# A change to a kernel

A Trainium2 kernel in Tile. Each change is traced through the code before it is run; then its result is given, and at the end why.

## The inputs

From the reference program:

~~~python
kernel_name = 'mk_sandwich_d2_jaxref_r4_e142e5'
~~~

The reference program's inputs, by name, type and shape:

~~~text
L0_attn_x: float32 [4, 1024, 256]
L0_attn_Wq: float32 [256, 256]
L0_attn_Wk: float32 [256, 256]
L0_attn_Wv: float32 [256, 256]
L0_attn_proj: float32 [256, 64]
L0_ffn_gate_w: float32 [8, 256]
L0_ffn_w_gate: float32 [8, 256, 352]
L0_ffn_w_up: float32 [8, 256, 352]
L0_ffn_w_down: float32 [8, 352, 256]
L0_ffn_sw_gate: float32 [256, 704]
L0_ffn_sw_up: float32 [256, 704]
L0_ffn_sw_down: float32 [704, 256]
L1_attn_Wq: float32 [256, 1024]
L1_attn_Wk: float32 [256, 1024]
L1_attn_Wv: float32 [256, 1024]
L1_attn_Wo: float32 [1024, 256]
L1_ffn_ln1_g: float32 [256]
L1_ffn_ln1_b: float32 [256]
L1_ffn_Wqkv: float32 [256, 768]
L1_ffn_Wproj: float32 [256, 256]
L1_ffn_ln2_g: float32 [256]
L1_ffn_ln2_b: float32 [256]
L1_ffn_Wgate: float32 [256, 8]
L1_ffn_W1: float32 [8, 256, 1024]
L1_ffn_b1: float32 [8, 1024]
L1_ffn_W2: float32 [8, 1024, 256]
L1_ffn_b2: float32 [8, 256]
~~~

## The kernel

This version passes the check below. Parts that the changes do not touch are left out, as marked.

~~~python
import math
from contextlib import ExitStack
import concourse.bass as bass
import concourse.tile as tile
from concourse import mybir
from concourse._compat import with_exitstack
from concourse.masks import make_causal_mask, make_identity, make_upper_triangular
F32 = mybir.dt.float32
BF16 = mybir.dt.bfloat16
I32 = mybir.dt.int32
AF = mybir.ActivationFunctionType
ALU = mybir.AluOpType
ENGINES = {mybir.EngineType.PE, mybir.EngineType.DVE, mybir.EngineType.Activation}
AX = mybir.AxisListType
PSUM = bass.MemoryType.PSUM
DRAM = bass.MemoryType.DRAM
P = 128
D = 256
NC = D // P
B = 4
L = 1024
TPB = L // P
# ... lines 23 to 29 left out
H3, HD3 = 16, 64
# ... lines 31 to 35 left out
MASK = -(2.0**100)
def chunks(width):
    return [(i, min(P, width - i * P)) for i in range((width + P - 1) // P)]
class Ctx:
    def __init__(self, ctx, tc):
        self.tc, self.nc = tc, tc.nc
        nc = tc.nc
        self.const = ctx.enter_context(tc.tile_pool(name="const", bufs=1))
        self.small = ctx.enter_context(tc.tile_pool(name="small", bufs=3))
        self.turn = 0
        self.ident = self.const.tile([P, P], F32, name="ident")
        make_identity(nc, self.ident)
        self.mask = self.const.tile([P, P], F32, name="causal")
        make_causal_mask(nc, self.mask, MASK)
        self.ident16 = self.const.tile([P, P], BF16, name="ident16")
        nc.vector.tensor_copy(self.ident16, self.ident)
        self.mask16 = self.const.tile([P, P], BF16, name="causal16")
        nc.vector.tensor_copy(self.mask16, self.mask)
        self.mhalf = self.const.tile([P, TPB], F32, name="mhalf")
        nc.gpsimd.memset(self.mhalf, -0.5)
        self.rev = self.const.tile([P, TPB, E], F32, name="rev")
        for e in range(E):
            nc.gpsimd.memset(self.rev[:, :, e : e + 1], float(E - e))
    def open_psum(self, ctx, name, banks=0):
        self.banks = banks
        self.psum = ctx.enter_context(self.tc.tile_pool(name=name, bufs=2, space=PSUM, reuse_waits="tile"))
    def big(self, name):
        return self.psum.tile([P, 1024], F32, tag="big", name=name)
    def bank(self, name):
        return self.psum.tile([P, 512], F32, tag="bank", name=name, bufs=self.banks)
    def tr(self, name):
        if self.banks:
            return self.bank(name)
        return self.psum.tile([P, 512], F32, tag="tr", name=name)
    def acc(self, name):
        if self.banks:
            return self.bank(name)
        return self.psum.tile([P, 512], F32, tag="acc", name=name)
    def copy(self, out, in_):
        self.turn ^= 1
        if self.turn:
            self.nc.vector.tensor_copy(out, in_)
        else:
            self.nc.scalar.copy(out, in_)
    def stats(self, rows, kept=""):
        nc, n = self.nc, len(rows)
        st = self.small.tile([P, TPB, 6], F32, tag="st", name="st")
        bufs = 8 if kept else 3
        mv = self.small.tile([P, TPB, 2], F32, tag="mv" + kept, name="mv", bufs=bufs)
        ve = self.small.tile([P, TPB], F32, tag="ve", name="ve")
        rstd = self.small.tile([P, TPB], F32, tag="rstd" + kept, name="rstd", bufs=bufs)
# ... lines 87 to 97 left out
    def add_normalised(self, x, rows, pool):
        nc, n = self.nc, len(rows)
        mv, rstd = self.stats(rows)
        shift = self.small.tile([P, TPB], F32, tag="shift", name="shift")
# ... lines 102 to 110 left out
    def transposed(self, out, rows, affine=None):
        nc = self.nc
        for c in range(NC):
            for j in range(0, len(rows), 4):
                n = min(4, len(rows) - j)
                ps = self.tr("ps_t")
                for k in range(n):
                    nc.tensor.transpose(
                        ps[:, k * P : (k + 1) * P],
                        rows[j + k][:, c * P : (c + 1) * P],
                        self.ident,
                    )
                to = out[:, c, j * P : (j + n) * P]
                if affine is None:
                    self.copy(to, ps[:, : n * P])
# ... lines 126 to 141 left out
    def router(self, ps):
        lg = self.small.tile([P, TPB, E], F32, tag="lg", name="lg")
        self.nc.vector.tensor_copy(lg.rearrange("p a e -> p (a e)"), ps[:, : TPB * E])
        return self.softmax(lg)
    def softmax(self, lg):
        nc, small = self.nc, self.small
        m = small.tile([P, TPB], F32, tag="lgm", name="lgm")
        nc.vector.tensor_reduce(m, lg, AX.X, ALU.max)
        nc.vector.tensor_tensor(lg, lg, self.wide(m), ALU.subtract)
        sc = small.tile([P, TPB, E], F32, tag="sc", name="sc")
        nc.scalar.activation(sc, lg, AF.Exp)
        s = small.tile([P, TPB], F32, tag="lgs", name="lgs")
        nc.vector.tensor_reduce(s, sc, AX.X, ALU.add)
        nc.vector.reciprocal(s, s)
        nc.vector.tensor_tensor(sc, sc, self.wide(s), ALU.mult)
        return sc
    @staticmethod
    def wide(a):
        return a.unsqueeze(2).to_broadcast([P, TPB, E])
    def top(self, sc):
        nc, small = self.nc, self.small
        m = small.tile([P, TPB], F32, tag="topm", name="topm")
        nc.vector.tensor_reduce(m, sc, AX.X, ALU.max)
        eq = small.tile([P, TPB, E], F32, tag="topeq", name="topeq")
        nc.vector.tensor_tensor(eq, sc, self.wide(m), ALU.is_equal)
        nc.vector.tensor_tensor(eq, eq, self.rev, ALU.mult)
        r = small.tile([P, TPB], F32, tag="topr", name="topr")
        nc.vector.tensor_reduce(r, eq, AX.X, ALU.max)
        oh = small.tile([P, TPB, E], F32, tag="oh", name="oh", bufs=6)
        nc.vector.tensor_tensor(oh, self.rev, self.wide(r), ALU.is_equal)
        return oh
    def top2(self, sc):
        first = self.top(sc)
        rest = self.small.tile([P, TPB, E], F32, tag="rest", name="rest")
# ... lines 176 to 185 left out
class LinearAttention:
    def __init__(self, k, pool, Wq, Wk, WvT, proj):
        nc = k.nc
        self.k, self.pool = k, pool
        wq = per_chunk(nc, pool, Wq, "l0_wq", tag="xn", bufs=2)
        wk = per_chunk(nc, pool, Wk, "l0_wk", tag="xn", bufs=2)
        pr = per_chunk(nc, pool, proj, "l0_proj")
        self.wvT = per_chunk(nc, pool, WvT, "l0_wvT")
        self.m = []
        for w, name in ((wq, "l0_mq"), (wk, "l0_mk")):
            m = pool.tile([P, NC, PF], F32, name=name)
            ps = k.acc("ps_m")
            for c in range(NC):
                for ec in range(NC):
                    nc.tensor.matmul(
                        ps[:, c * PF : (c + 1) * PF],
                        w[:, ec, c * P : (c + 1) * P],
                        pr[:, ec, :],
                        start=(ec == 0),
                        stop=(ec == NC - 1),
                    )
            k.copy(m.rearrange("p c f -> p (c f)"), ps[:, : NC * PF])
            self.m.append(m)
# ... lines 209 to 215 left out
    def batch(self, x, b):
# ... lines 217 to 226 left out
        ps = k.big("ps_q")
# ... lines 228 to 235 left out
        ps = k.acc("ps_k")
# ... lines 237 to 244 left out
        ps = k.acc("ps_kx")
# ... lines 246 to 253 left out
        k.copy(kxT.rearrange("p c f -> p (c f)"), ps[:, : NC * PF])
        kv = pool.tile([PF, D + 1], F32, tag="kv", name="kv", bufs=2)
        nc.gpsimd.memset(kv[:, D : D + 1], 1.0)
        ps = k.acc("ps_kv")
# ... lines 258 to 262 left out
        k.copy(kv[:, :D], ps[:PF, :D])
        y = xn
        for j in range(TPB):
# ... lines 266 to 269 left out
            z = k.small.tile([P, 1], F32, tag="z", name="z")
            nc.vector.tensor_scalar(z, ps[:, D : D + 1], 1e-8, None, ALU.add)
            nc.vector.reciprocal(z, z)
            nc.scalar.activation(y[:, j, :], ps[:, :D], AF.Copy, scale=z)
        k.add_normalised(rows, [y[:, j, :] for j in range(TPB)], pool)
class SwigluMoe:
    GROUP = 4
    WIDE = 2 * P
# ... lines 278 to 281 left out
    def __init__(self, k, ctx, gateT, w_gate, w_up, w_down, sw_gate, sw_up, sw_down):
# ... lines 283 to 287 left out
        dram = ctx.enter_context(tc.tile_pool(name="moe_slots", bufs=1, space=DRAM))
        self.rows_in = dram.tile([NT * P + 1, D], F32, name="moe_in")
        self.slots_out = dram.tile([self.BLOCKS * self.WIDE, D], F32, name="moe_out")
# ... lines 291 to 316 left out
        self.part = numbers("part", [1], [[0, 1]], mult=1)
        self.column = numbers("column", [P], [[1, P]])
        self.token = numbers("token", [NT], [[P, NT]], base=-n, mult=1)
        self.before = pool.tile([P, E, E], F32, name="moe_before")
# ... lines 321 to 338 left out
    def route(self, x, b):
        k, nc, pool = self.k, self.k.nc, self.pool
        at = slice(b * TPB, (b + 1) * TPB)
# ... lines 342 to 355 left out
        ps = k.tr("ps_logits")
# ... lines 357 to 359 left out
        mask = k.small.tile([P, TPB, E], F32, tag="mask", name="mask", bufs=2)
        nc.vector.tensor_tensor(mask, first, second, ALU.add)
        comb = k.small.tile([P, TPB, E], F32, tag="comb", name="comb", bufs=2)
        nc.vector.tensor_tensor(comb, mask, sc, ALU.mult)
        s = k.small.tile([P, TPB], F32, tag="combs", name="combs")
        nc.vector.tensor_reduce(s, comb, AX.X, ALU.add)
        nc.vector.tensor_scalar(s, s, 1e-20, None, ALU.add)
        nc.vector.reciprocal(s, s)
        nc.vector.tensor_tensor(comb, comb, k.wide(s), ALU.mult)
        nc.vector.tensor_scalar(comb, comb, ROUTE_SCALE, None, ALU.mult)
        m2 = mask.rearrange("p a e -> p (a e)")
        ps = k.tr("ps_count")
# ... lines 372 to 374 left out
        before = k.small.tile([P, TPB, E], F32, tag="before", name="before", bufs=2)
# ... lines 376 to 384 left out
        count = k.small.tile([P, TPB, E], F32, tag="count", name="count", bufs=2)
# ... lines 386 to 389 left out
        t = k.small.tile([P, TPB, E], F32, tag="pick", name="pick", bufs=2)
        for i, oh in enumerate((first, second)):
            nc.gpsimd.tensor_copy(self.hot[:, at, i, :], oh)
            for out, values in ((self.rank, count), (self.weight, comb)):
                nc.vector.tensor_tensor(t, values, oh, ALU.mult)
                nc.vector.tensor_reduce(out[:, at, i], t, AX.X, ALU.add)
    def place(self):
# ... lines 397 to 408 left out
        def rows(a, m):
            return a.unsqueeze(1).to_broadcast([P, m, a.shape[1]])
        over = tt(
            new(E, n), self.seen.unsqueeze(2).to_broadcast([P, E, n]), self.full, ALU.is_gt
# ... lines 413 to 417 left out
        for i, out in enumerate(self.rows):
            each, at = (F2, (i - 1) * P) if i else (P, 0)
            row = new(nb)
            nc.vector.tensor_scalar(row, expert, float(each), float(at), ALU.mult, ALU.add)
            nc.vector.tensor_scalar(out, row, self.part, None, ALU.add)
# ... lines 423 to 427 left out
        slot = summed(tt(new(2 * NT, E), hot, rows(first, 2 * NT), ALU.mult))
# ... lines 429 to 437 left out
        ps = k.acc("ps_src")
# ... lines 439 to 448 left out
    def swiglu(self, xT, cols, wg, wu):
# ... lines 450 to 452 left out
        for f, n in chunks(F2):
            ps = k.big("ps_gu")
            for half, w in ((0, wg), (1, wu)):
                for c in range(NC):
                    nc.tensor.matmul(
                        ps[:n, half * 512 : half * 512 + W],
# ... lines 459 to 468 left out
        ps = k.acc("ps_y")
# ... lines 470 to 477 left out
    def always(self, b):
        k, nc = self.k, self.k.nc
        for g0 in range(0, TPB, self.GROUP):
            for h, (wg, wu, wd) in enumerate(self.shared):
                hT = self.swiglu(self.xT[b], slice(g0 * P, (g0 + self.GROUP) * P), wg, wu)
                for t0 in range(0, self.GROUP, 2):
# ... lines 484 to 486 left out
                    if h == 0:
                        k.copy(y, ps)
# ... lines 489 to 506 left out
    def chosen(self, j):
        k, nc, pool = self.k, self.k.nc, self.work
        at = slice(j * self.WIDE, (j + 1) * self.WIDE)
        wg, wu, wd = self.got.pop(j)
# ... lines 511 to 518 left out
        xT = self.pool.tile([P, NC, L], F32, tag="moe_xT", name="moe_xTb", bufs=self.KEPT)
        ps = k.tr("ps_xin")
        for c in range(NC):
            for t in range(2):
                nc.tensor.transpose(
                    ps[:, (2 * c + t) * P : (2 * c + t + 1) * P],
                    xin[:, t, c * P : (c + 1) * P], k.ident,
                )
        k.copy(xT[:, :, : self.WIDE], ps.rearrange("p (c t) -> p c t", c=NC))
        hT = self.swiglu(xT, slice(0, self.WIDE), wg, wu)
        ps = self.down(hT, 0, wd)
        y = pool.tile([P, 2, D], F32, tag="moe_yb", name="moe_yb", bufs=2)
        k.copy(y.rearrange("p t d -> p (t d)"), ps)
        nc.scalar.dma_start(self.slots_out[at, :].rearrange("(s p) d -> p s d", p=P), y)
    def combine(self, x, b):
        k, nc, pool = self.k, self.k.nc, self.work
        for n0 in range(b * TPB, (b + 1) * TPB, self.GROUP):
            tiles = range(n0, n0 + self.GROUP)
            got = self.pool.tile([P, TPB, D], F32, tag="moe_xn", name="moe_got", bufs=2)
            for n in tiles:
                for i in range(2):
                    t = got[:, 2 * (n - n0) + i, :]
                    nc.gpsimd.indirect_dma_start(
                        out=t, out_offset=None, in_=self.slots_out,
                        in_offset=bass.IndirectOffsetOnAxis(ap=self.dest[:, n, i : i + 1], axis=0),
                    )
                    y = self.y[:, n, :]
                    nc.vector.scalar_tensor_tensor(
                        y, t, self.weight[:, n, i : i + 1], y, ALU.mult, ALU.add
                    )
            k.add_normalised([x[:, n, :] for n in tiles], [self.y[:, n, :] for n in tiles], pool)
    def run(self, x):
        with self.k.tc.tile_pool(name="moe_work", bufs=1, reuse_waits="tile") as pool:
            self.work, self.got = pool, {}
            self.route(x, B - 1)
            self.place()
            self.always(B - 2)
            for j in range(self.BLOCKS):
                self.chosen(j)
                if j + self.AHEAD < self.BLOCKS:
                    self.fetch(j + self.AHEAD)
            self.always(B - 1)
            for b in range(B):
                self.combine(x, b)
# ... lines 563 to 569 stand in the diff
        self.wk = per_chunk(nc, pool, Wk, "l1_wk")
        self.wv = per_chunk(nc, pool, Wv, "l1_wv")
        self.wo = pool.tile([P, self.NP, D], F32, name="l1_wo")
        nc.sync.dma_start(self.wo, Wo.rearrange("(c p) n -> p c n", p=P))
        self.wide_mask = pool.tile([P, 512], F32, name="l1_mask")
        nc.vector.memset(self.wide_mask, 0.0)
        nc.vector.tensor_copy(self.wide_mask[:, 512 - P :], k.mask)
# ... lines 577 to 582 stand in the diff
        with self.k.tc.manual_schedule(engines=ENGINES):
            for j in range(TPB):
                self.measure(x, 0, j)
            for j in range(TPB):
                self.norm(x, 0, j)
                self.flip(0, j)
            for w in range(3):
                self.project(0, 0, w)
            self.scores(steps[0])
            for n, step in enumerate(steps):
# ... lines 593 to 599 stand in the diff
                        self.measure(x, b + 1, at)
                    if 0 <= at - 5 < TPB:
                        self.norm(x, b + 1, at - 5)
                    if 0 <= at - 7 < TPB:
                        self.flip(b + 1, at - 7)
                after = n // TPB + 1
                if 2 <= i < 5 and after < len(pairs):
                    self.project(*pairs[after], i - 2)
                if b > 0:
                    at = hp * TPB + i - 1
                    if 0 <= at < TPB:
# ... lines 611 to 619 stand in the diff
                    self.finish(B - 1, j)
                if j >= 2:
                    self.add(x, B - 1, j - 2, kept)
    def measure(self, x, b, j):
        if j == 0:
            self.xn[b] = self.pool.tile([P, TPB, D], F32, tag="xn", name="xn3", bufs=2)
            self.xT[b] = self.pool.tile([P, NC, L], F32, tag="xT", name="xT3", bufs=2)
        self.st[b, j] = self.k.stats([x[:, b * TPB + j, :]], "3")
    def norm(self, x, b, j):
        row = x[:, b * TPB + j, :]
        self.k.normalise(self.xn[b][:, j, :], row, self.st.pop((b, j)), 0)
    def flip(self, b, j):
        k, nc = self.k, self.k.nc
        ps = k.bank("ps_t")
        for c in range(NC):
            nc.tensor.transpose(
                ps[:, c * P : (c + 1) * P], self.xn[b][:, j, c * P : (c + 1) * P], k.ident
            )
        k.copy(
            self.xT[b][:, :, j * P : (j + 1) * P],
            ps[:, : NC * P].rearrange("p (c t) -> p c t", c=NC),
        )
    def project(self, b, hp, which):
        k, nc, pool, xT = self.k, self.k.nc, self.pool, self.xT[b]
        if which == 2:
            t = pool.tile([P, TPB, 2, HD3], F32, tag="v", name="v", bufs=2)
            for h in range(0, TPB, 4):
                ps = k.bank("ps_v")
                for j in range(4):
                    for c in range(NC):
                        nc.tensor.matmul(
                            ps[:, j * P : (j + 1) * P], xT[:, c, (h + j) * P : (h + j + 1) * P],
                            self.wv[:, c, hp * P : (hp + 1) * P],
                            start=(c == 0), stop=(c == NC - 1),
                        )
                k.copy(t[:, h : h + 4].rearrange("p j a d -> p (j a d)"), ps)
            self.v[b, hp] = t
            return
        w, name = ((self.wq, "qT"), (self.wk, "kT"))[which]
        t = pool.tile([P, L], F32, tag=name, name=name, bufs=2)
        for h in range(0, L, 512):
            ps = k.bank("ps_qk")
            for c in range(NC):
                nc.tensor.matmul(
                    ps, w[:, c, hp * P : (hp + 1) * P], xT[:, c, h : h + 512],
                    start=(c == 0), stop=(c == NC - 1),
                )
            if which == 0:
                nc.scalar.activation(t[:, h : h + 512], ps, AF.Copy, scale=1.0 / math.sqrt(HD3))
            else:
                nc.vector.tensor_copy(t[:, h : h + 512], ps)
        self.qk[b, hp] = (*self.qk.get((b, hp), ()), t)
    def scores(self, step):
        k, nc, pool = self.k, self.k.nc, self.pool
        b, hp, i = step
        qT, kT = self.qk[b, hp]
        n = (i + 1) * P
        parts, nms = [], []
# ... lines 678 to 684 stand in the diff
                    ps[a][:, :w], qT[rows, i * P : (i + 1) * P], kT[rows, c : c + w],
                    start=True, stop=True,
                )
            nm = k.small.tile([P, 2], F32, tag="nm3", name="nm", bufs=6)
# ... lines 689 to 706 stand in the diff
            )
        sums = self.sums[b, hp, i // self.G]
        es = [pool.tile([P, L], F32, tag="e", name="e", bufs=4)[:, :n] for _ in range(2)]
        for c, w, ps, sign in parts:
            for a in range(2):
                nc.scalar.activation(
                    es[a][:, c : c + w], ps[a][:, :w], AF.Exp, bias=nm[:, a : a + 1], scale=sign,
                    accum_out=sums[:, i % self.G, a, c // 512 : c // 512 + 1],
                )
# ... lines 716 to 752 stand in the diff
        del self.e[step]
        eT, v = self.eT.pop(step), self.v[b, hp]
        if i % self.G == 0:
            self.o = k.psum.tile([P, 512], F32, tag="o", name="ps_o", bufs=1)
        at = i % self.G * P
        for t in range(i + 1):
            for a in range(2):
                nc.tensor.matmul(
                    self.o[a * HD3 : (a + 1) * HD3, at : at + P], v[:, t, a, :],
                    eT[a * (i + 1) + t],
                    start=(t == 0), stop=(t == i),
                )
        if i % self.G == self.G - 1:
            part = b, i // self.G
            if hp == 0:
# ... lines 768 to 774 stand in the diff
        at = j % self.G * P
        for hp in range(self.NP):
            nc.tensor.matmul(
                ps[:, :D], self.oT[b, j // self.G][:, hp, at : at + P], self.wo[:, hp, :],
                start=(hp == 0), stop=(hp == self.NP - 1),
            )
        row = self.xn[b][:, j, :]
        nc.vector.tensor_tensor(row, ps[:, :D], row, ALU.add)
        self.added[b, j] = k.stats([row], "3")
    def add(self, x, b, j, kept):
        k, nc, n = self.k, self.k.nc, b * TPB + j
        t = self.pool.tile([P, D], F32, tag="lnout", name="lnout", bufs=3)
        k.normalise(t, self.xn[b][:, j, :], self.added.pop((b, j)), 0)
        nc.gpsimd.tensor_tensor(x[:, n, :], x[:, n, :], t, ALU.add)
        if j % 2:
            nc.sync.dma_start(kept[:, n - 1 : n + 1, :], x[:, n - 1 : n + 1, :])
class RopeBlock:
    SLOT = 32
    PER = P // SLOT
    NG = H4 // PER
    VW = HD4 + 1
    LEAD = 12
    BUSY = {mybir.EngineType.PE, mybir.EngineType.DVE, mybir.EngineType.Activation,
            mybir.EngineType.Pool}
    def __init__(self, k, ctx, keep, w):
        nc, tc = k.nc, k.tc
        self.k = k
        self.keep = keep
        self.affine1 = self.pair_of(w["ln1_g"], w["ln1_b"], "ln1")
        self.affine2 = self.pair_of(w["ln2_g"], w["ln2_b"], "ln2")
        self.wgate = per_chunk(nc, keep, w["Wgate"], "wgate")
        self.dest = keep.tile([P, NT, 2], I32, name="dest")
        self.gates = keep.tile([P, NT, 2], F32, name="gates")
        self.src = keep.tile([P, SLOTS // P], I32, name="src")
        dram = ctx.enter_context(tc.tile_pool(name="slots", bufs=1, space=DRAM))
        self.rows_in = dram.tile([NT * P + 1, D], F32, name="rows_in")
        self.slots_out = dram.tile([ROWS, D], F32, name="slots_out")
        pool = self.pool = ctx.enter_context(tc.tile_pool(name="rope", bufs=1, reuse_waits="tile"))
        self.psum = ctx.enter_context(tc.tile_pool(name="psum4", bufs=1, space=PSUM, reuse_waits="tile"))
        self.wqkv = per_chunk(nc, pool, w["Wqkv"], "wqkv")
        self.wproj = per_chunk(nc, pool, w["Wproj"], "wproj")
        self.cos = pool.tile([P, TPB, 4, HD4 // 2], F32, name="cos")
        self.sin = pool.tile([P, TPB, 4, HD4 // 2], F32, name="sin")
        nc.sync.dma_start(self.cos, w["cos"])
# ... lines 819 to 853 left out
        nc.sync.dma_start(
            self.rows_in[NT * P :, :].rearrange("p (h d) -> p h d", d=P),
            zero[:1].unsqueeze(1).to_broadcast([1, NC, P]),
        )
        nc.sync.dma_start(
            self.slots_out[:P, :].rearrange("p (h d) -> p h d", d=P),
            zero.unsqueeze(1).to_broadcast([P, NC, P]),
        )
        nc.gpsimd.memset(self.kpad[:, :, HD4 : HD4 + 1], 1.0)
        self.values = []
        for j in range(2):
            v = pool.tile([P, TPB, H4 * self.VW + self.SLOT - self.VW], F32, name=f"v4_{j}")
            nc.gpsimd.memset(v, 1.0)
            self.values.append(v)
        self.kT, self.qT, self.norm, self.nms, self.os = {}, {}, {}, {}, {}
# ... lines 869 to 876 left out
    def pair_of(self, g, b, name):
        out = []
        for src, s in ((g, "g"), (b, "b")):
            t = self.keep.tile([P, NC], F32, name=f"{name}_{s}")
            with self.k.nc.allow_non_contiguous_dma(reason="a vector over partitions"):
# ... lines 882 to 884 left out
    def bank(self, tag):
        if tag == "misc":
            self.turns += 1
            tag = self.spare[self.turns % len(self.spare)]
        bufs = {"main": 4, "exp": 3, "sums": 1}[tag]
        return self.psum.tile([P, 512], F32, tag=tag, name=f"ps_{tag}", bufs=bufs)
    def new(self, shape, name, bufs):
        return self.pool.tile([P, *shape], F32, tag=name, name=name, bufs=bufs)
    def run(self, x):
        self.x = x
        blocks = [(b, h) for b in range(B) for h in range(TPB // 4)]
        groups = [(b, h, g) for b, h in blocks for g in range(self.NG)]
        sets_a = [(*bhg, *s) for bhg in groups for s in self.maxima_of(*bhg[1:])]
        sets_b = [(*bhg, t) for bhg in groups for t in self.keys_of(bhg[1])]
        steps = []
        for n in range(len(sets_b) + self.LEAD):
            a = n if n < len(sets_a) else None
            q = n - self.LEAD if n >= self.LEAD else None
            steps += [(a, q, None)] if a is None or q is None else [(a, q, 0), (a, q, 1)]
        at_a, at_b = {}, {}
        for n, (a, q, _) in enumerate(steps):
            at_a[a] = at_b[q] = n
        self.queue(blocks, groups, sets_a, sets_b, at_a, at_b)
        with self.k.tc.manual_schedule(engines=self.BUSY):
# ... lines 909 to 912 left out
            for n, (a, q, half) in enumerate(steps):
                alone = half is None
                parts_a, parts_b = [], []
                if a is not None:
# ... lines 917 to 919 left out
                    heads = range(self.PER) if alone else (2 * half, 2 * half + 1)
                    parts_a = [self.open_a(s, r, "exp" if alone and r > 1 else "main")
                               for r in heads]
                if q is not None:
                    s = sets_b[q]
                    if half != 1:
                        self.must(("query", *s[:3]))
                        et = self.new([self.PER, 512], "et", 3)
                    heads = range(self.PER) if alone else (2 - 2 * half, 3 - 2 * half)
                    parts_b = [self.open_b(s, r, "main" if alone and r > 1 else "exp")
                               for r in heads]
                    if half != 1 and len(behind) > 1:
                        self.values_b(*behind.pop(0))
                    for r, ps in parts_b:
                        self.exp_b(s, et, r, ps)
                    if half != 0:
# ... lines 936 to 939 left out
                self.between(n, half)
# ... lines 941 to 944 left out
    class Task:
        def __init__(self, name, due, fn, bank, after, soonest):
            self.name, self.due, self.fn, self.bank = name, due, fn, bank
            self.after, self.soonest = after, soonest
    def queue(self, blocks, groups, sets_a, sets_b, at_a, at_b):
# ... lines 950 to 954 left out
        sums = {}
        for n, s in enumerate(sets_b):
            sums[s[:3]] = at_b.get(n + 2, at_b[len(sets_b) - 1] + 1)
        end = {bh: sums[(*bh, self.NG - 1)] for bh in blocks}
        def add(name, due, fn, *args, bank=True, after=(), soonest=-10**6):
            self.tasks[name] = self.Task(name, due, lambda: fn(*args), bank, after, soonest)
        def ago(name, order, n, back):
            return [(name, *order[n - back])] if n >= back else []
        tiles = [(b, 4 * h + j) for b, h in blocks for j in range(4)]
        pairs = [(b, i // 2) for b, i in tiles[::2]]
        free = [0, 0]
        for n, (b, i) in enumerate(tiles):
# ... lines 967 to 969 left out
            if n >= 4:
                apart = (begin - first[(*blocks[n // 4 - 1], 0)]) / 4
            d = begin - 1 - (3 - j) * max(6, min(12, apart))
            if j == 0:
                if n >= 12:
                    free[0] = end[blocks[n // 4 - 3]] + 1
                if n >= 16:
                    free[1] = end[blocks[n // 4 - 4][0], TPB // 4 - 1] + 1
                add(("stats", b, h), d - 28, self.stats_of, b, h, bank=False,
                    after=ago("rows", tiles, n, 5))
            add(("rows", b, i), d - 16, self.rows_of, b, i, bank=False,
# ... lines 981 to 987 left out
            add(("rotate", b, i), d - 7, self.rotate, b, i, bank=False,
                after=[("qkv1", b, i), *ago("pads", tiles, n, 1)])
            add(("pads", b, i), d - 5, self.pads, b, i, bank=False,
# ... lines 991 to 995 left out
        for n, bhg in enumerate(groups):
            s = last[bhg]
            add(("nms", *bhg), s + 1, self.gather, *bhg, bank=False,
                after=ago("query", groups, n, 1), soonest=s)
            add(("query", *bhg), s + 2, self.augment, *bhg, after=[("nms", *bhg)], soonest=s + 1)
            s = sums[bhg]
            add(("of", *bhg), s + 4, self.sums_of, *bhg, soonest=s + 2,
                after=ago("oT", pairs, n // 4 * 2 + 1, 2))
        for n, (b, u) in enumerate(pairs):
            h, j = divmod(u, 2)
            s = end[b, h] + 5 + 2 * j
            add(("oT", b, u), s + 1, self.turn_out, b, u,
                after=[("of", b, h, g) for g in range(self.NG)] + ago("proj", pairs, n, 2),
                soonest=s)
            add(("proj", b, u), s + 4, self.project, b, u, after=[("oT", b, u)], soonest=s + 2)
            for i in (2 * u, 2 * u + 1):
                add(("stats2", b, i), s + 6 + i % 2, self.stats2_of, b, i, bank=False,
                    after=[("proj", b, u)], soonest=s + 4)
            if j == 1:
                add(("rstd2", b, h), s + 8, self.rstd2_of, b, h, bank=False,
                    after=[("stats2", b, 4 * h + v) for v in range(4)], soonest=s + 5)
            s = end[b, h] + 15 + 4 * j
            for i in (2 * u, 2 * u + 1):
                sent = ago("t2T", pairs, n, 2)
                add(("t2", b, i), s + 2 + i % 2, self.t2_of, b, i, bank=False,
# ... lines 1021 to 1026 left out
        for b in range(B):
# ... lines 1028 to 1030 left out
            for n, (name, part, bank) in enumerate(self.routing(b)):
                name = ("route", b, *name)
                add(name, e + 2 * n + 2, part, bank=bank, after=before, soonest=e + 2 * n)
# ... lines 1034 to 1043 left out
    def drain(self, which):
        for t in sorted(self.tasks.values(), key=lambda t: t.due):
            if which(t) and t.name in self.tasks:
                self.one(t)
    def between(self, n, half):
        ways = [(False, 24), (True, -2)] if half == 0 else [(False, 24), (True, 24), (True, 8)]
        for bank, ahead in ways:
            can = [
                t for t in self.tasks.values()
                if t.bank == bank and t.soonest <= n and t.due <= n + ahead
# ... lines 1054 to 1062 left out
    def open_a(self, s, r, tag):
        b, h, g, i, c, w = s
        ps = self.bank(tag)
# ... lines 1066 to 1071 left out
    def max_a(self, s, r, ps):
        b, h, g, i, c, w = s
        nc = self.k.nc
        if (b, h, g) not in self.nms:
            self.nms[b, h, g] = self.new([h + 1, 4, self.PER], f"nm4{h}", 2)
        out, own = self.nms[b, h, g][:, c // 512, i % 4, r : r + 1], ps[:, :w]
        if c + w == (i + 1) * P:
            nc.vector.tensor_tensor_reduce(
                out=own, in0=own, in1=self.wide_mask[:, 512 - w :], scale=-1.0,
                scalar=-MASK, op0=ALU.add, op1=ALU.min, accum_out=out,
# ... lines 1082 to 1084 left out
    def gather(self, b, h, g):
        nc = self.k.nc
        nm = self.nms.pop((b, h, g))
        own = self.mpad.rearrange("p (i r) d -> p i r d", i=4)[:, :, :, HD4]
        if h == 0:
            nc.vector.tensor_copy(own, nm[:, 0])
        else:
            nc.vector.tensor_tensor(own, nm[:, 0], nm[:, 1], ALU.min)
    def augment(self, b, h, g):
        nc = self.k.nc
        pt = self.bank("misc")
        for j in range(4):
            nc.tensor.transpose(
                pt[:, j * P : (j + 1) * P],
                self.mpad[:, j * self.PER : (j + 1) * self.PER, :].rearrange("p r d -> p (r d)"),
                self.k.ident,
            )
        q = self.qT[b, h][:, g, :]
        nc.vector.tensor_tensor(q, q, pt, ALU.add)
# ... lines 1104 to 1106 left out
    def open_b(self, s, r, tag):
# ... lines 1108 to 1110 left out
        ps = self.bank(tag)[:, : 512 - off]
# ... lines 1112 to 1127 left out
    def values_b(self, s, et):
# ... lines 1129 to 1131 left out
        if t == first:
            self.sums = self.bank("sums")
        for r in range(self.PER):
            at = r * self.SLOT
            v0 = (g * self.PER + r) * self.VW
            self.k.nc.tensor.matmul(
                self.sums[at : at + self.SLOT, off:],
                self.values[b % 2][:, t, v0 : v0 + self.SLOT], et[:, r, off:],
                start=(t == first), stop=(t == last),
            )
        if t == last:
            o = self.os[b, h, g] = self.new([512], "os", 3)
            self.k.nc.scalar.copy(o, self.sums)
    def stats_of(self, b, h):
# ... lines 1146 to 1155 left out
        half = self.k.mhalf[:, :4]
        tt(t, var, self.eps, ALU.add)
        tt(r1, t, half, ALU.pow)
# ... lines 1159 to 1161 left out
        tt(r2, t, half, ALU.pow)
# ... lines 1163 to 1182 left out
    def turn_to(self, rows):
        ps = self.bank("misc")
        for c in range(NC):
            for j, row in enumerate(rows):
                to = (2 * c + j) * P
                self.k.nc.tensor.transpose(
                    ps[:, to : to + P], row[:, c * P : (c + 1) * P], self.k.ident
                )
        return ps
    def turn_rows(self, b, u):
        ps = self.turn_to([self.hs.pop((b, i)) for i in (2 * u, 2 * u + 1)])
        hT = self.hTs[b, u] = self.new([NC, 2 * P], "hT4", 2)
        self.affine_to(hT, ps, self.affine1)
    def qkv(self, b, i, a):
        nc = self.k.nc
        half = 3 * D // 2
# ... lines 1199 to 1202 left out
        ps = self.bank("misc")
        for c in range(NC):
            nc.tensor.matmul(
                ps[:, :half], hT[:, c, :], self.wqkv[:, c, a * half : (a + 1) * half],
                start=(c == 0), stop=(c == NC - 1),
            )
        nc.scalar.copy(to, ps[:, :half])
    def rotate(self, b, i):
        nc = self.k.nc
        qkv = self.rows.pop((b, i))
# ... lines 1213 to 1217 left out
        for s in range(2):
            nc.gpsimd.tensor_tensor(
                tb[:, :, :, s, :], qk[:, :, :, 1 - s, :],
                sin[:, :, s, :].unsqueeze(1).to_broadcast([P, H4, 2, h2]),
                ALU.mult,
            )
        nc.vector.tensor_tensor(
            ta, qkv[:, :, : 2 * HD4],
            self.cos[:, i].rearrange("p a d -> p (a d)").unsqueeze(1).to_broadcast([P, H4, 2 * HD4]),
            ALU.mult,
        )
        v = self.values[b % 2][:, i, : H4 * self.VW].rearrange("p (h d) -> p h d", h=H4)
        nc.gpsimd.tensor_copy(v[:, :, :HD4], qkv[:, :, 2 * HD4 :])
        self.turned[b, i] = ta, tb
    def pads(self, b, i):
        ta, tb = self.turned.pop((b, i))
# ... lines 1234 to 1238 left out
    def to_slots(self, b, i, a):
# ... lines 1240 to 1244 left out
        pt = self.bank("misc")
        for g in range(self.NG):
            nc.tensor.transpose(
                pt[:, g * P : (g + 1) * P],
                pad[:, g * self.PER : (g + 1) * self.PER, :].rearrange("p h d -> p (h d)"),
                self.k.ident,
            )
        out = to[key][:, :, i % 4 * P : (i % 4 + 1) * P]
        pt = pt.rearrange("p (g t) -> p g t", g=self.NG)
        nc.scalar.copy(out, pt)
    def sums_of(self, b, h, g):
        nc = self.k.nc
        ps = self.bank("misc")
        o = self.os.pop((b, h, g))
        for j in range(4):
            nc.tensor.transpose(
                ps[:, j * P : (j + 1) * P], o[:, j * P : (j + 1) * P], self.k.ident
# ... lines 1262 to 1264 left out
        nc.vector.reciprocal(r, o4[:, :, :, HD4])
        if g == 0:
            self.outs[b, h] = self.new([4, self.NG, self.PER, HD4], "o4", 1)
        nc.vector.tensor_tensor(
            self.outs[b, h][:, :, g], o4[:, :, :, :HD4],
            r.unsqueeze(3).to_broadcast([P, 4, self.PER, HD4]), ALU.mult,
        )
    def turn_out(self, b, u):
        o = self.outs[b, u // 2]
        ps = self.turn_to(
            [o[:, i].rearrange("p g r d -> p (g r d)") for i in (u % 2 * 2, u % 2 * 2 + 1)]
        )
        oT = self.oTs[b, u] = self.new([NC, 2, P], "oT4", 2)
        self.k.nc.scalar.copy(oT.rearrange("p c j t -> p (c j t)"), ps)
    def project(self, b, u):
        oT = self.oTs.pop((b, u))
        pp = self.bank("misc")
        for j in range(2):
            for c in range(NC):
                self.k.nc.tensor.matmul(
                    pp[:, j * D : (j + 1) * D], oT[:, c, j, :], self.wproj[:, c, :],
# ... lines 1286 to 1297 left out
    def rstd2_of(self, b, h):
        tt = self.k.nc.gpsimd.tensor_tensor
        mv = self.mv2.pop((b, h))
# ... lines 1301 to 1317 left out
        ps = self.turn_to([self.t2[b, i] for i in (2 * u, 2 * u + 1)])
        t = self.t2T[b, u] = self.new([NC, 2 * P], "t2T", 1)
        self.affine_to(t, ps, self.affine2)
    def logits_of(self, b, u):
# ... lines 1322 to 1324 left out
        xT = self.t2T.pop((b, u))
        ps = self.bank("misc")
# ... lines 1327 to 1335 left out
    def routing(self, b):
        k, nc, pool, small = self.k, self.k.nc, self.pool, self.k.small
        own = {}
        def scores():
            own["sc"] = k.softmax(self.lg.pop(b))
        def first():
            own["oh"] = [k.top(own["sc"])]
        def second():
            sc = own["sc"]
            rest = small.tile([P, TPB, E], F32, tag="rest", name="rest")
            nc.vector.scalar_tensor_tensor(rest, own["oh"][0], -2.0, sc, ALU.mult, ALU.add)
            own["oh"].append(k.top(rest))
        def mask():
            own["mask"] = small.tile([P, TPB, E], F32, tag="mask", name="mask", bufs=2)
            nc.vector.tensor_tensor(own["mask"], *own["oh"], ALU.add)
        def counts():
            m2 = own["mask"].rearrange("p a e -> p (a e)")
            ps = self.bank("misc")
# ... lines 1354 to 1358 left out
        def befores():
            both = own["both"]
            before = own["before"] = small.tile(
# ... lines 1362 to 1372 left out
        def slots():
            count = own["count"] = small.tile([P, TPB, E], F32, tag="count", name="count", bufs=2)
            nc.vector.tensor_tensor(count, own["both"][:, 0], own["before"], ALU.add)
            slot = own["slot"] = small.tile([P, TPB, E], F32, tag="slot", name="slot", bufs=2)
            nc.vector.tensor_tensor(slot, count, self.first, ALU.add)
        def choice(i):
            oh = own["oh"][i]
            t = small.tile([P, TPB, E], F32, tag="pick", name="pick", bufs=2)
            def pick(values, name):
                out = small.tile([P, TPB], F32, tag=name, name=name)
                nc.vector.tensor_tensor(t, values, oh, ALU.mult)
# ... lines 1384 to 1394 left out
        def sort():
            at = slice(b * TPB, (b + 1) * TPB)
# ... lines 1397 to 1399 left out
            tt(self.dest[:, at, 0], s0, s1, ALU.min)
            tt(self.dest[:, at, 1], s0, s1, ALU.max)
            tt(to[0], s0, s1, ALU.is_lt)
            tt(to[1], s0, s1, ALU.is_ge)
            for n, (a, c) in enumerate(((g0, g1), (g1, g0))):
                tt(to[2], to[0], a, ALU.mult)
                tt(to[3], to[1], c, ALU.mult)
                tt(self.gates[:, at, n], to[2], to[3], ALU.add)
# ... lines 1408 to 1413 left out
        def table(tiles):
            ps = self.bank("misc")
# ... lines 1416 to 1432 left out
        parts = [((name,), part, name == "counts") for name, part in parts]
# ... lines 1434 to 1438 left out
def gelu_experts(k, block, w, out, x, kept):
# ... lines 1440 to 1443 left out
    with ExitStack() as ctx:
        pool = ctx.enter_context(tc.tile_pool(name="experts", bufs=1, reuse_waits="tile"))
        b1 = pool.tile([P, E, nf], F32, name="b1")
        with nc.allow_non_contiguous_dma(reason="biases over partitions"):
            nc.sync.dma_start(b1, w["b1"].rearrange("e (f p) -> p e f", p=P))
        b2 = pool.tile([P, E, D], F32, name="b2")
        nc.sync.dma_start(
            b2.rearrange("p e d -> p (e d)"),
            w["b2"].rearrange("e d -> (e d)").partition_broadcast(P),
# ... lines 1453 to 1462 left out
        for e in range(E):
# ... lines 1464 to 1468 left out
            for s in range(nslot):
                at = e * nslot + s
                nc.gpsimd.indirect_dma_start(
                    out=xin[:, s, :], out_offset=None, in_=block.rows_in,
                    in_offset=bass.IndirectOffsetOnAxis(ap=block.src[:, at : at + 1], axis=0),
# ... lines 1474 to 1494 left out
                    )
                nc.vector.tensor_tensor(y[:, s, :], ps[:, :D], b2[:, e, :], ALU.add)
            if e == E - 1:
                for n in range(NT):
                    add_slot(n, 0, block.slots_out[: P + e * CAP, :])
            nc.scalar.dma_start(
                block.slots_out[P + e * CAP : P + (e + 1) * CAP, :].rearrange(
                    "(s p) d -> p s d", p=P
                ),
                y,
            )
        G = 4
        for n0 in range(0, NT, G):
            xo = pool.tile([P, G, D], F32, tag="xo", name="xo", bufs=3)
            nc.sync.dma_start(xo, kept[:, n0 : n0 + G, :])
            for n in range(n0, n0 + G):
                add_slot(n, 1, block.slots_out)
            rows = [x[:, n, :] for n in range(n0, n0 + G)]
            k.add_normalised([xo[:, j, :] for j in range(G)], rows, pool)
            nc.sync.dma_start(out[:, n0 : n0 + G, :], xo)
@with_exitstack
def sandwich(ctx, tc, w, out):
    nc = tc.nc
    k = Ctx(ctx, tc)
    x = k.const.tile([P, NT, D], F32, name="x")
    src = w["x"].rearrange("b (n p) d -> p (b n) d", p=P)
    for b in range(B):
        nc.sync.dma_start(x[:, b * TPB : (b + 1) * TPB, :], src[:, b * TPB : (b + 1) * TPB, :])
    out = out.rearrange("b (n p) d -> p (b n) d", p=P)
    dram = ctx.enter_context(tc.tile_pool(name="kept", bufs=1, space=DRAM))
    kept = dram.tile([P, NT, D], F32, name="kept")
    with ExitStack() as stage:
        k.open_psum(stage, "psum1")
        moe = SwigluMoe(
            k, stage, w["gateT"], w["w_gate"], w["w_up"], w["w_down"],
            w["sw_gate"], w["sw_up"], w["sw_down"],
        )
        with tc.tile_pool(name="first", bufs=1, reuse_waits="tile") as pool:
            lin = LinearAttention(k, pool, w["Wq0"], w["Wk0"], w["WvT0"], w["proj"])
            lin.batch(x, 0)
            for b in range(B - 1):
                lin.batch(x, b + 1)
                moe.route(x, b)
                if b:
# ... lines 1539 to 1547 stand in the diff
            block = RopeBlock(k, rope, keep, w)
            block.run(x)
        with ExitStack() as stage:
            k.open_psum(stage, "psum5")
            gelu_experts(k, block, w, out, x, kept)
def rope_tables():
    import numpy as np
    f = np.float32
    inv = f(1.0) / np.power(f(10000.0), np.arange(0, HD4, 2, dtype=f) / f(HD4))
    ang = np.arange(L, dtype=f)[:, None] * inv
    sin, cos = np.sin(ang), np.cos(ang)
    s = f(1.0 / math.sqrt(HD4))
    tables = (
        np.stack([cos * s, cos * s, cos, cos], 1),
        np.stack([-sin * s, sin * s, -sin, sin], 1),
    )
    return [
        np.ascontiguousarray(t.reshape(TPB, P, 4, HD4 // 2).transpose(1, 0, 2, 3)) for t in tables
    ]
def kernel(**inputs):
    import numpy as np
    import concourse.bacc as bacc
    from concourse.bass_utils import run_bass_kernel_spmd
    cos, sin = rope_tables()
    given = {
        "x": inputs["L0_attn_x"],
        "Wq0": inputs["L0_attn_Wq"],
        "Wk0": inputs["L0_attn_Wk"],
        "WvT0": np.asarray(inputs["L0_attn_Wv"]).T,
        "proj": inputs["L0_attn_proj"],
        "gateT": np.asarray(inputs["L0_ffn_gate_w"]).T,
        "w_gate": inputs["L0_ffn_w_gate"],
        "w_up": inputs["L0_ffn_w_up"],
        "w_down": inputs["L0_ffn_w_down"],
        "sw_gate": inputs["L0_ffn_sw_gate"],
        "sw_up": inputs["L0_ffn_sw_up"],
        "sw_down": inputs["L0_ffn_sw_down"],
        "Wq1": inputs["L1_attn_Wq"],
        "Wk1": inputs["L1_attn_Wk"],
        "Wv1": inputs["L1_attn_Wv"],
        "Wo1": inputs["L1_attn_Wo"],
        "ln1_g": inputs["L1_ffn_ln1_g"],
        "ln1_b": inputs["L1_ffn_ln1_b"],
        "Wqkv": inputs["L1_ffn_Wqkv"],
# ... lines 1592 to 1615 left out
~~~

## The check

Each version is built for the chip and then run in the instruction-level simulator with its race detector on. The run must end, and the outputs must be finite and agree with the reference within bounds. A version can fail by a data race, a semaphore race, a deadlock, NaN or inf, wrong values, a read of memory that it has not written, or a refusal by the build. The simulator fills memory that was never written with NaN and refuses most reads of bytes that still belong to an earlier tile. Tile gives a tile its slot at its first write; tiles of one tag take their slots in the order in which the code first writes them, while other ready work may be reordered; a deadlock over slots is found when the kernel is built.

## Change 1, to the kernel above

~~~diff
--- before.py
+++ after.py
@@ -563,7 +563,8 @@
 class CausalAttention:
     NP = H3 // 2
     G = 4
-    def __init__(self, k, pool, Wq, Wk, Wv, Wo):
+    SB = 4
+    def __init__(self, k, pool, dram, Wq, Wk, Wv, Wo):
         nc = k.nc
         self.k, self.pool = k, pool
         self.wq = per_chunk(nc, pool, Wq, "l1_wq")
@@ -577,6 +578,9 @@
         self.xn, self.xT, self.qk, self.v, self.oT = {}, {}, {}, {}, {}
         self.st, self.added = {}, {}
         self.e, self.eT, self.o, self.sums, self.r = {}, {}, {}, {}, {}
+        self.r_there = [
+            dram.tile([2, self.G, P], F32, name=f"l1_r{g}") for g in range(TPB // self.G)
+        ]
     def run(self, x, kept):
         pairs = [(b, hp) for b in range(B) for hp in range(self.NP)]
         steps = [(b, hp, i) for b, hp in pairs for i in range(TPB)]
@@ -593,7 +597,9 @@
                 b, hp, i = step
                 if n + 1 < len(steps):
                     self.scores(steps[n + 1])
-                self.turn(step, 0)
+                if n > 0:
+                    self.values(steps[n - 1])
+                self.turn(step)
                 if b + 1 < B:
                     at = n % (self.NP * TPB) - (self.NP - 3) * TPB
                     if 0 <= at < TPB:
@@ -611,9 +617,6 @@
                         self.finish(b - 1, at)
                     if 0 <= at - 2 < TPB:
                         self.add(x, b - 1, at - 2, kept)
-                if n > 0:
-                    self.values(steps[n - 1])
-                self.turn(step, 1)
             self.values(steps[-1])
             for j in range(TPB + 2):
                 if j < TPB:
@@ -678,7 +681,9 @@
         for c in range(0, n, 512):
             w = min(512, n - c)
             last = c + w == n
-            ps = [k.bank("ps_s") for _ in range(2)]
+            ps = [
+                k.psum.tile([P, 512], F32, tag="s", name="ps_s", bufs=self.SB) for _ in range(2)
+            ]
             for a in range(2):
                 rows = slice(a * HD3, (a + 1) * HD3)
                 nc.tensor.matmul(
@@ -689,18 +694,16 @@
             for a in range(2):
                 s = ps[a][:, :w]
                 if last:
+                    least = nms[0][:, a : a + 1] if nms else -MASK
                     nc.vector.tensor_tensor_reduce(
                         out=s, in0=s, in1=self.wide_mask[:, 512 - w :], scale=-1.0,
-                        scalar=-MASK, op0=ALU.add, op1=ALU.min, accum_out=nm[:, a : a + 1],
+                        scalar=least, op0=ALU.add, op1=ALU.min, accum_out=nm[:, a : a + 1],
                     )
                 else:
                     nc.vector.tensor_reduce(nm[:, a : a + 1], s, AX.X, ALU.max, negate=True)
             parts.append((c, w, ps, -1.0 if last else 1.0))
             nms.append(nm)
-        nm = nms[0]
-        if len(nms) > 1:
-            nm = k.small.tile([P, 2], F32, tag="nm3", name="nm", bufs=6)
-            nc.vector.tensor_tensor(nm, nms[0], nms[1], ALU.min)
+        nm = nms[-1]
         if i % self.G == 0:
             self.sums[b, hp, i // self.G] = k.small.tile(
                 [P, self.G, 2, i // self.G + 1], F32, tag=f"sums{i // self.G}", name="sums", bufs=2
@@ -716,37 +719,39 @@
         self.e[step] = [e[:, t * P : (t + 1) * P] for e in es for t in range(i + 1)]
         self.eT[step] = []
         if i % self.G == self.G - 1:
-            sums = self.sums.pop((b, hp, i // self.G))
-            r = k.small.tile([P, self.G, 2], F32, tag="r3", name="r3", bufs=2)
-            if i // self.G:
-                nc.vector.tensor_tensor(r, sums[:, :, :, 0], sums[:, :, :, 1], ALU.add)
-                nc.vector.reciprocal(r, r)
-            else:
-                nc.vector.reciprocal(r, sums[:, :, :, 0])
-            wide = pool.tile([P, self.G, 2, HD3], F32, tag="rw", name="rw", bufs=1)
-            nc.gpsimd.tensor_copy(wide, r.unsqueeze(3).to_broadcast([P, self.G, 2, HD3]))
-            self.r[step] = wide
-    def turn(self, step, half):
+            self.totals(step)
+    def totals(self, step):
+        k, nc = self.k, self.k.nc
+        b, hp, i = step
+        g = i // self.G
+        sums = self.sums.pop((b, hp, g))
+        r = k.small.tile([P, self.G, 2], F32, tag="r3", name="r3", bufs=2)
+        if g:
+            nc.vector.tensor_tensor(r, sums[:, :, :, 0], sums[:, :, :, 1], ALU.add)
+            nc.vector.reciprocal(r, r)
+        else:
+            nc.vector.reciprocal(r, sums[:, :, :, 0])
+        there = self.r_there[g]
+        with nc.allow_non_contiguous_dma(reason="a transpose of 8 columns"):
+            for a in range(2):
+                nc.sync.dma_start(there[a].rearrange("j q -> q j"), r[:, :, a])
+        rT = self.r[b, hp, g] = self.pool.tile([P, self.G * P], F32, tag="rT", name="rT", bufs=3)
+        for a in range(2):
+            nc.sync.dma_start(
+                rT[a * HD3 : (a + 1) * HD3],
+                there[a].rearrange("j q -> (j q)").partition_broadcast(HD3),
+            )
+    def turn(self, step):
         k, nc, pool = self.k, self.k.nc, self.pool
         blocks = self.e[step]
-        banks = [blocks[c : c + 4] for c in range(0, len(blocks), 4)]
-        at = len(banks) // 2
-        for some in banks[at:] if half else banks[:at]:
+        for c in range(0, len(blocks), 4):
+            some = blocks[c : c + 4]
             pt = k.bank("ps_eT")
             for j, block in enumerate(some):
                 nc.tensor.transpose(pt[:, j * P : (j + 1) * P], block, k.ident)
             eT = pool.tile([P, 512], F32, tag="eT", name="eT", bufs=8)
             k.copy(eT[:, : len(some) * P], pt[:, : len(some) * P])
             self.eT[step] += [eT[:, j * P : (j + 1) * P] for j in range(len(some))]
-        if half == 1 and step in self.r:
-            wide = self.r.pop(step)
-            pt = k.bank("ps_r")
-            for j in range(self.G):
-                nc.tensor.transpose(
-                    pt[:, j * P : (j + 1) * P], wide[:, j].rearrange("p a d -> p (a d)"), k.ident
-                )
-            self.rT = pool.tile([P, self.G * P], F32, tag="rT", name="rT", bufs=2)
-            nc.scalar.copy(self.rT, pt)
     def values(self, step):
         k, nc, pool = self.k, self.k.nc, self.pool
         b, hp, i = step
@@ -768,7 +773,9 @@
                 self.oT[part] = pool.tile(
                     [P, self.NP, self.G * P], F32, tag="oT", name="oT", bufs=2
                 )
-            nc.vector.tensor_tensor(self.oT[part][:, hp, :], self.o, self.rT, ALU.mult)
+            oT = self.oT[part][:, hp, :]
+            k.copy(oT, self.o)
+            nc.gpsimd.tensor_tensor(oT, oT, self.r.pop((b, hp, i // self.G)), ALU.mult)
     def finish(self, b, j):
         k, nc = self.k, self.k.nc
         ps = k.bank("ps_wo")
@@ -1539,9 +1546,9 @@
                     moe.always(b - 1)
         moe.run(x)
     with ExitStack() as stage:
-        k.open_psum(stage, "psum3", banks=7)
+        k.open_psum(stage, "psum3", banks=7 - CausalAttention.SB)
         pool = stage.enter_context(tc.tile_pool(name="attn", bufs=1, reuse_waits="tile"))
-        attn = CausalAttention(k, pool, w["Wq1"], w["Wk1"], w["Wv1"], w["Wo1"])
+        attn = CausalAttention(k, pool, dram, w["Wq1"], w["Wk1"], w["Wv1"], w["Wo1"])
         attn.run(x, kept)
     with tc.tile_pool(name="keep", bufs=1, reuse_waits="tile") as keep:
         with ExitStack() as rope:
~~~

### Trace

1. Diff in order.
 - `__init__` takes `dram`, adds `SB = 4`, and makes two DRAM tiles `l1_r0`, `l1_r1` of [2, 4, 128].
 - `run`: `values(steps[n - 1])` moves from the end of the trip to right after `scores`. `turn` becomes one call after it, so both now precede the norm, project and finish work.
 - `scores`: PSUM tag "s" with 4 banks instead of "bank". The minimum over two parts is chained through `scalar=least`.
 - `totals`: reciprocals go to DRAM and come back broadcast as `rT`, bufs=3.
 - `turn`: all transposes at once, with no `ps_r`.
 - `values`: `k.copy(oT, self.o)`, then a GpSimd multiply by `rT`.
 - `open_psum`: `banks=7 - CausalAttention.SB`, which is 3.

2. PSUM space. Tag "bank" has 3, tag "s" 4, tag "o" 1, each tile [P, 512] F32, 2 KiB. The sum is 8 banks, exactly what a partition has. No `big`, `tr` or `acc` tile of their own tags is drawn in this stage, since `if self.banks` sends those two to "bank". It fits.

3. Chained minimum. For i = 5, n = 768: part c = 0, w = 512 is not last, and `nm` is the negated max. Part c = 512, w = 256 is last, and its min starts from `nms[0][:, a : a + 1]`, written by DVE just before. The Vector engine takes a [P, 1] operand as scalar, and `nm` is F32. Whether this builder entry accepts an AP there is not printed. For i < 4 there is one part and `least` is `-MASK`, as before. With `nm = nms[-1]` the value is min(nms[0], own), the same as the removed minimum. Tag "nm3" has 6 buffers and uses fewer than before.

4. "s" slots. A step takes at most two parts of two banks, 4. The next step's matmuls wait for the exps of the step before, which stand earlier in ACT order and depend only on earlier work. No cycle comes from that.

5. DRAM round trip. `there[a].rearrange("j q -> q j")` is [128, 4], as is `r[:, :, a]`. The read `(j q)` broadcast to 64 partitions gives rT[a*64+d, j*128+q], which matches `self.o[a * HD3 : ..., at : at + P]` with at = j*128. A DMA that reads another's bytes needs its completion semaphore, as the Trainium skill's DMA page says; `there` is a Tile DRAM tile, so Tile's access history draws that edge, and also the WAR edge for the next pair. `l1_r0` and `l1_r1` are two separate DRAM tiles. The layout is right.

6. GpSimd operands. `oT` and `rT` are both SBUF; the PSUM read of `self.o` is in `k.copy`, on VectorE or ScalarE. This respects the PSUM page's rule that GpSimd never touches PSUM. `self.r` is keyed (b, hp, g), stored in `scores` of i = 3 or 7 and popped in `values` of the same step. The keys agree, and at most two `rT` are live out of 3.

7. "e" and "eT" slots. `scores(n+1)` writes two "e" tiles while step n holds two; step n-1's were fully read by `turn` in the trip before. 4 suffice. "eT": at most 4 tiles for n-1 plus 4 for n, out of 8. `values(n-1)` stands before `turn(n)`, so this closes even more easily than before.

8. The moved `values` against "oT". Does moving it ahead of `finish` break the slot order? `self.oT[part]` has `tag="oT"`, `bufs=2`, allocated when `hp == 0` at i % 4 == 3. Batch 0 creates (0,0) and (0,1), filling both slots. `finish(b, j)` reads `self.oT[b, j // self.G]`, so (0,0) is read by `finish(0, 0..3)`. During batch 1, `at = hp * TPB + i - 1` with hp = 0 gives `finish(0, 3)` in the trip with i = 4, n = 68.
 In that same trip `values(steps[67])` is step (1, 0, 3): i % 4 == 3 and hp == 0, so tile (1,0) is created and `k.copy(oT, self.o)` is its first write. It needs a slot, and the earliest one is released only after `finish(0, 3)`. Earlier, `values` ran after `finish(0, 3)` in the trip; now it runs before. So the copy waits for a matmul emitted later.

9. Can `finish(0, 3)` get past the blocked copy? The loop is under `manual_schedule(engines=ENGINES)`, with PE, DVE and Activation in code order. Call X the engine that holds the blocked copy, Y the other. PE itself is not stopped by the copy, so the question is banks: `finish` needs `k.bank("ps_wo")` out of 3.
 Trip n = 68, i = 4, 10 blocks: `turn` takes three banks t0, t1, t2 (4, 4, 2 blocks). `k.copy` alternates, so the copies land on Y, X, Y.
 - t0: copied on Y; bank freed.
 - t1: copy is on X behind the blocked `oT` copy; bank held.
 - t2: its copy is on Y, but it is the first write of the third "eT" tile, and tiles of one tag are first written in code order. The second "eT" tile's first write is stuck on X, so t2 is held too.

10. After `turn` at i = 4: `2 <= i < 5`, so `self.project(*pairs[after], 2)` comes next, before `finish`. It draws a bank for h = 0, taking the one t0 freed; its `k.copy` falls on X and is stuck. The h = 4 bank has no slot: t1, t2 and v0 hold all three. PE stops at those matmuls, and the `ps_wo` matmuls stand behind them on PE.
 The measure, norm and flip work for b + 1 starts at n % 64 = 40, so nothing there alters this trip.

11. The cycle: the `oT` copy waits for the release after `finish(0, 3)`'s matmul; that matmul waits on PE order for project's second bank; that bank waits for a copy on X, or for t2 behind t1's first write; X waits on the `oT` copy. Neither parity of `self.turn` changes it, since X and Y swap together. Had the "eT" order not bound t2, one bank would have circulated; the stated order of first writes within a tag removes that way out.

12. Remaining place: `finish(0, 4)` onward reads (0,1), whose successor (1,1) is created by `values` of i = 7 in trip i = 8, that is hp = 1, i = 0, at = 7. `finish(0, 7)` stands in that same trip, again after `values`: the same inversion a second time.

13. Weighing: data layout, spaces and engine legality close, apart from the AP scalar, whose acceptance is unprinted and which stays a smaller risk. The slot inversion on "oT" is fixed by the code order and met in batch 1 on every schedule. The forecast is a deadlock over slots, found when the kernel is built.

Verdict before the run: it deadlocks (chance of passing: 5 in 100).

### Result

The version deadlocked.

~~~text
DeadlockException: Deadlock detected!
Tile oT_9349 (needed by I-9350, InstTensorCopy from kernel.py::77) is waiting for a slot of tag 'oT' (without tag= or offset=, a tile's tag is its name) of pool 'attn' (bufs=2); all of that tag's slots are held by oT_6064, oT_6306.
Tile ps_v_9382 (needed by I-9383, InstMatmult from kernel.py::653) is waiting for a slot of tag 'bank' of pool 'psum3' (bufs=3); all of that tag's slots are held by ps_eT_9359, ps_eT_9366, ps_v_9372.
If the tiles on a line above must be live at the same time, raise bufs= for their tag or give some of them another tag.
  line 1619, in kernel: with tile.TileContext(nc) as tc:
~~~

## Trying a fix

Steps 8 to 12 found this fault: oT_9349 waits while oT_6064 and oT_6306 hold both slots, and step 10's second project bank is ps_v_9382, blocked by ps_eT_9359, ps_eT_9366 and ps_v_9372. Each group's last finish must precede the next batch's claim.

~~~diff
--- before.py
+++ after.py
@@ -613,5 +613,5 @@
                     self.project(*pairs[after], i - 2)
                 if b > 0:
-                    at = hp * TPB + i - 1
+                    at = hp * TPB + i
                     if 0 <= at < TPB:
                         self.finish(b - 1, at)
~~~

finish(0, 3) now falls in trip 67 and finish(0, 7) in trip 71, one trip before the values calls that claim their slots in trips 68 and 72. finish(0, 0) in trip 64 reads group 0, and group 1, completed by values(steps[63]), is first read in trip 68. No tile is added, and the finish and add work in trips 64 to 73 stays clear of measure, from trip 104. The remaining risk is a hidden fault in the DRAM round trip or the chained minimum; a pass is likely. Chance of passing: 85 in 100.

The patched version passed the check.

The pass confirms that moving `finish` one trip earlier cures both slot inversions and leaves the change whole. It gives up one trip of distance: a group's first `finish` now comes four trips after its last `values`, not five. The claims about single trips were counted from the code and were not reported by the run. The patched version was not run on a chip.

## Why change 1 failed

The rule comes from the message and the stated slot order: a slot is released only after its tile's last use, here a read, so when all of the tag's slots are held, in engines held to code order, the last use of at least one holder must not depend on work behind the waiting writer.

Before the change, `values` stood after `finish` in the trip. That position protected the "oT" claim even where the last read and the claim shared a trip.

On a chip. The build stops while the instructions are being ordered, so no program exists and nothing reaches a chip.

The trace in hindsight. The forecast was right, by the true cause. Steps 8 to 11 decided it, and the message's holders, two `ps_eT` and one `ps_v`, are the three banks that steps 9 and 10 leave held. The recount agrees: step 67 is (1, 0, 3), the blocks are 4, 4, 2, and `project` in n = 68 is the value projection of pairs[9].

Step 11's remark that without the "eT" order "one bank would have circulated" was not run. Step 9's account of the third bank is inference from the stated order; the message shows only that the bank is held.

The patched version leaves `scalar=least` and the bank split alone and passes, so the open doubt of step 3 is settled: the builder accepts the operand.

To carry over. When a call that first writes a tile of a shared tag is moved earlier in a manually ordered loop, find, of the tiles that then hold the tag's slots, the one whose last read comes first, and check that this read can complete without any work that stands behind the waiting write in its engine's order. A read that precedes the write in the code is safe where neither its own inputs, nor the bank or slot that it needs, nor any work ahead of it in its engine's order waits on the write or on work behind it; for a read that follows it on another engine, count the PSUM banks taken between them, and follow the order of first writes within each tag.
